# Curve-shaped token mixing, latent attention and a top-2 expert layer

A Trainium2 kernel in raw Bass, and a series of changes to it. Each change is traced through the code, then its result is given.

The kernel runs in two parts, `front` and `experts`, and every engine follows its own program with semaphores as the only order between engines. `front` handles eight batches in sixteen attention turns: it normalises tokens, builds queries and keys as three stacked pieces in `qs` and `ks`, takes scores, exponentials and values, routes each token to two experts, and scatters its rows into `slot_rows` by indirect DMA. The rows from `MROW` up in `qs` and `ks` carry the row maxima and the value -1.0, so that the shifted scores subtract the maximum inside the matmul. `experts` walks sixteen units, one per expert and choice, with weights and activations split into a high and a low part, GELU on ScalarE, and an accumulating indirect DMA back into `out`. Buffers such as `row`, `xr`, `yo` and the split weights are reused in rotation, and counts such as `sent`, `added`, `y_sb` and `w_split` say when a slot is free.

## The kernel

This version passes the check below. Parts that the changes do not touch are left out, as marked.

~~~python
from contextlib import ExitStack
import numpy as np
import concourse.bass as bass
from concourse import mybir
F32 = mybir.dt.float32
F32R = mybir.dt.float32r
BF16 = mybir.dt.bfloat16
I32 = mybir.dt.int32
U32 = mybir.dt.uint32
ALU = mybir.AluOpType
ACT = mybir.ActivationFunctionType
AX_X = mybir.AxisListType.X
P = 128
B = 8
NT = 3
T = NT * P
DIM = 256
KC = DIM // P
LAT = 64
HEADS = 16
HD = DIM // HEADS
HALF = HEADS // 2
CH = 3
PTS = 16
E = 8
TOPK = 2
FFN = 1024
FC = FFN // P
TILES = B * NT
CAP = TILES * P // E
CT = CAP // P
SLOTS = TOPK * E * CAP
EPS = 1e-5
SCALE = 1.0 / np.sqrt(HD)
MASKED = -1.0e30
Q_PARTS = (0, 0, 0, 1, 1, 2)
K_PARTS = (0, 1, 2, 0, 1, 0)
MROW = len(Q_PARTS) * HD
MPARTS = 2
SROWS = MROW + MPARTS
GH = 4
BANK_TILES = ((0, 2), (1,))
NW = KC * FFN
TOKENS = B * T
OUT_ROWS = TOKENS + P
ROW = DIM + 4
ROUTER_STEPS = 29
RANK_STEP = 14
FAR = float(1 << 20)
NPRM = 9 + 3 + 48 + 48 + 3 + 1 + DIM
MAT_UK = KC * P + KC * DIM
MAT_WO = MAT_UK + 2 * DIM
NMAT = MAT_WO + KC * DIM + KC * E
def rows_to_all(ap, n):
    return bass.AP(tensor=ap.tensor, offset=ap.offset, ap=[[0, P], [1, n]])
def build(nc, x, txt, params, mats, w1, w2, out):
    slot_rows = nc.dram_tensor("slot_rows", [SLOTS, ROW], F32, kind="Internal").ap()
    with ExitStack() as ctx:
        def sb(name, shape, dt=F32, where=None):
            return (where or ctx).enter_context(nc.sbuf_tensor(name, shape, dt))
        banks = [ctx.enter_context(nc.psum_tensor(f"bank{i}", [P, 512], F32)) for i in range(2)]
        s_bank = ctx.enter_context(nc.psum_tensor("s_bank", [P, 3, 512], F32))
        t_bank = ctx.enter_context(nc.psum_tensor("t_bank", [P, 3, 512], F32))
        ident = sb("ident", [P, P])
        wr = [sb(f"wr{i}", [P, NW]) for i in range(2)]
        w_in = [ctx.enter_context(nc.semaphore(f"w_in{i}")) for i in range(2)]
        sent = [ctx.enter_context(nc.semaphore(f"sent{q}")) for q in range(2)]
        sent_last = ctx.enter_context(nc.semaphore("sent_last"))
        res_out = ctx.enter_context(nc.semaphore("res_out"))
# ... lines 70 to 73 left out
def front(nc, common, wr, w_in, routed, x, txt, params, mats, w1, w2, slot_rows, out):
    ident, banks, s_bank, t_bank, sb = common
    sent, sent_last, res_out = routed
    IT = NT - 1
    W = DIM
    KE = TOPK * E
    NG = 2
    FIRST, LAST = -1, 2 * B + 4
    def live(b):
        return 0 <= b < B
    def turn_live(n):
        return 0 <= n < 2 * B
    def late(b):
        return 2 <= b < B
    with ExitStack() as own:
        def buf(name, shape, dt=F32):
            return sb(name, shape, dt, own)
        def sem(name):
            return own.enter_context(nc.semaphore(name))
# ... lines 93 to 106 left out
        slope_t = prm[:, 60:108]
        conv_t = prm[:, 108:111]
        convb_t = prm[:, 111:112]
        curve_w = buf("curve_w", [P, CH * PTS])
        minus_s = buf("minus_s", [P, CH])
        warm = buf("warm", [P, NT])
        mat = buf("mat", [P, NMAT])
        dkv = mat[:, 0:KC * P].rearrange("p (c n) -> p c n", c=KC)
        uq = mat[:, KC * P:KC * P + KC * DIM].rearrange("p (c n) -> p c n", c=KC)
        uk = mat[:, MAT_UK:MAT_UK + DIM]
        uv = mat[:, MAT_UK + DIM:MAT_WO]
        wo = mat[:, MAT_WO:MAT_WO + KC * DIM].rearrange("p (c n) -> p c n", c=KC)
        rw = mat[:, MAT_WO + KC * DIM:NMAT].rearrange("p (c e) -> p c e", c=KC)
# ... lines 120 to 142 left out
        tri = buf("tri", [P, P], BF16)
        ones = buf("ones", [P, P], BF16)
        iota_i = buf("iota_i", [P, TOPK, E], I32)
        base_i = buf("base_i", [P, TOPK, E], I32)
        iota_e = buf("iota_e", [P, TOPK, E])
        base = buf("base", [P, TOPK, E])
        token = buf("token", [P, TILES + 1], I32)
        empty = buf("empty", [P, 1, ROW])
        stats2 = buf("stats2", [P, NT, 6])
        mv2 = buf("mv2", [P, NT, 2])
        ve2 = buf("ve2", [P, NT])
        rstd2 = buf("rstd2", [P, NT])
        row = [buf(f"row{q}", [P, NT, ROW]) for q in range(2)]
        rowT = buf("rowT", [P, KC, T])
# ... lines 157 to 173 left out
        slot_f = buf("slot_f", [P, NT, TOPK])
        slot_i = [buf(f"slot_i{q}", [P, NT, TOPK], I32) for q in range(2)]
        consts = sem("consts")
        masks = sem("masks")
        ones_made = sem("ones_made")
        minus_made = sem("minus_made")
        curve_made = sem("curve_made")
        warm_made = sem("warm_made")
        stack_soft = sem("stack_soft")
        routes_ready = sem("routes_ready")
        prm_in = sem("prm_in")
        mats_in = sem("mats_in")
        rest_in = sem("rest_in")
# ... lines 187 to 247 left out
        C = banks[1]
        OVER = 2 * B
        M = [banks[0], t_bank[:, 2, :]]
        M_b = banks[0][:, :].bitcast(BF16)
        NL = len(Q_PARTS) + len(K_PARTS)
        AT = (0, T + P, T)
        PIECES = 4
        def logit_bank(b):
            return C[:, T:T + NT * E] if b < B - 2 else s_bank[:, 0, 0:NT * E]
        def rank_bank(b):
            return C[:, T:T + NT * KE] if b < B - 2 else s_bank[:, 1, 0:NT * KE]
        def project_bank(b, k):
            return s_bank[:, 2, :] if b == B - 1 and k else M[0]
        def rows_bank(b, c):
            return M[1] if b == B - 1 and c else M[0]
        EARLY = 2
        EARLY_ORDER = (((0, 0), (1, 0), (2, 0), (0, 1), (1, 1), (3, 0), (0, 2), (1, 2), (2, 1), (3, 1), (2, 2), (3, 2)),
                       tuple((k, i) for half in ((0, 1), (2, 3)) for i in range(3) for k in half))
        EARLY_BANKS = (("s0", "s1", "s2", "t0"), (1, "C", 1, "C"))
        def bank_of(key):
            if key == "C":
                return C
            return M[key] if key in (0, 1) else (s_bank if key[0] == "s" else t_bank)[:, int(key[1]), :]
        def qk_step(b, k, stage):
            return 12 * b + (EARLY_ORDER[b].index((k, stage)) if b < EARLY else 3 * k + stage) + 1
        def part_made(b, k, stage):
            if b == 0:
                mine = [(kk, i) for kk, i in EARLY_ORDER[0] if kk % 2 == k % 2]
                return (part_dve if k % 2 else part_sb), mine.index((k, stage)) + 1
            return part_sb, qk_step(b, k, stage) - 6
        def part_key(b, k):
            return EARLY_BANKS[b][k] if b < EARLY else 1
        def stack_count(b, half):
            return 16 * (NL * (b + 1) - (len(K_PARTS) if half == 0 else 0))
        def stack(queue, b, k, stage, landed=None):
            half, s = k // 2, k % 2
            dst = (ks if s else qs)[b % 2][half]
            queue.wait_ge(*part_made(b, k, stage))
            if b >= 2 and stage == 0:
                queue.wait_ge(t_ready, 12 * (2 * (b - 2) + half + 1))
            for at, piece in enumerate(K_PARTS if s else Q_PARTS):
                if piece == stage:
                    queue.dma_start(dst[at * HD:(at + 1) * HD], part[k][stage][:, :]).then_inc(landed or stack_in[half], 16)
        block = own.enter_context(nc.Block())
        @block.sync
        def _(sp):
            def load_x(b):
                if b >= 2:
                    sp.wait_ge(g_step, 6 * (b - 2) + 6)
                sp.dma_start(xin[b % 2].rearrange("p c j w -> p (c j w)"), x[b]).then_inc(x_in[b % 2], 16)
            def empty_rows(i):
                if i == 0:
                    sp.wait_ge(empty_made, 3)
                    sp.dma_start(out[TOKENS:OUT_ROWS, :], empty[:, 0, 0:DIM]).then_inc(zeroed, 16)
                share = SLOTS // P // PIECES
                flat = slot_rows.rearrange("(a p) d -> p a d", p=P)
                sp.dma_start(flat[:, i * share:(i + 1) * share, :],
                             empty[:, :, :].to_broadcast([P, share, ROW])).then_inc(zeroed, 16)
            def store(b):
                if b < B - 1:
                    sp.wait_ge(res_done, b + 1)
                else:
                    sp.wait_ge(res_last, 1)
                sp.dma_start(out[b * T:(b + 1) * T, :].rearrange("(t p) d -> p t d", p=P),
                             hid[:, b, :, :]).then_inc(res_out, 16)
# ... lines 313 to 355 left out
            for i in range(2):
                sp.wait_ge(w_in[i], 16)
            sp.wait_ge(zeroed, 16 * (PIECES + 1))
        @block.gpsimd
        def _(pool):
            pool.memset(ident[:, :], 0.0).then_inc(consts, 1)
            pool.memset(eps_t[:, :], EPS).then_inc(consts, 1)
            pool.memset(neg_half[:, :], -0.5).then_inc(consts, 1)
            pool.wait_ge(consts, 3)
            pool.affine_select(out=ident[:, :], in_=ident[:, :], compare_op=ALU.not_equal, fill=1.0, base=0,
                               pattern=[[-1, P]], channel_multiplier=1).then_inc(consts, 1)
            pool.wait_ge(consts, 4)
            pool.tensor_copy(ident_b[:, :], ident[:, :]).then_inc(consts, 1)
            pool.memset(minus_b[:, :], 0.0).then_inc(masks, 1)
            pool.memset(mask_q[:, :], 0.0).then_inc(masks, 1)
            pool.memset(mask_k[:, :], 0.0).then_inc(masks, 1)
            pool.wait_ge(masks, 3)
            pool.affine_select(out=minus_b[:, :], in_=minus_b[:, :], compare_op=ALU.not_equal, fill=-1.0, base=0,
                               pattern=[[-1, P]], channel_multiplier=1).then_inc(masks, 1)
            pool.affine_select(out=mask_q[:, :], in_=mask_q[:, :], compare_op=ALU.is_ge, fill=MASKED, base=0,
                               pattern=[[-1, P]], channel_multiplier=1).then_inc(masks, 1)
            pool.affine_select(out=mask_k[:, :], in_=mask_k[:, :], compare_op=ALU.is_ge, fill=MASKED, base=0,
                               pattern=[[1, P]], channel_multiplier=-1).then_inc(masks, 1)
            pool.wait_ge(prm_in, 16)
            pool.tensor_scalar(minus_s[:, :], shift_t.rearrange("p (c n) -> p c n", c=CH)[:, :, 0], -1.0, None,
                               ALU.mult).then_inc(shifts_made, 1)
            for c in range(CH):
                pool.tensor_scalar(curve_w[:, c * PTS:(c + 1) * PTS], slope_t[:, c * PTS:(c + 1) * PTS],
                                   conv_t[:, c:c + 1], None, ALU.mult).then_inc(curve_made, 1)
            pool.memset(empty[:, :, :], 0.0).then_inc(empty_made, 1)
            pool.iota(token[:, :], pattern=[[P, TILES + 1]], base=0, channel_multiplier=1).then_inc(empty_made, 1)
            pool.wait_ge(empty_made, 2)
            pool.tensor_copy(empty[:, 0, DIM:DIM + 1].bitcast(I32), token[:, TILES:TILES + 1]).then_inc(empty_made, 1)
            pool.wait_ge(empty_made, 3)
            for q in range(2):
                pool.memset(vb[q][:, :, :, HD:2 * HD], 1.0).then_inc(ones_made, 1)
            pool.wait_ge(ones_made, 2)
            pool.memset(ks[0][0][MROW:SROWS, :, :], -1.0).then_inc(minus_made, 1)
            pool.wait_ge(minus_made, 1)
            def rstds(b):
                pool.wait_ge(var_done, NT * b + NT)
                pool.tensor_tensor(ve[:, :], mv[:, :, 1], eps_t[:, :], ALU.add).then_inc(ve_done, 1)
                pool.wait_ge(ve_done, b + 1)
                pool.tensor_tensor(rstd[:, :], ve[:, :], neg_half[:, :], ALU.pow).then_inc(rstd_done, 1)
            def rstds2(b):
                pool.wait_ge(var2_done, NT * b + NT)
                pool.tensor_tensor(ve2[:, :], mv2[:, :, 1], eps_t[:, :], ALU.add).then_inc(ve2_done, 1)
                pool.wait_ge(ve2_done, b + 1)
                pool.tensor_tensor(rstd2[:, :], ve2[:, :], neg_half[:, :], ALU.pow).then_inc(rstd2_done, 1)
            def residual(b):
                pool.wait_ge(row_done, (NT + 1) * b + NT + 1)
                pool.tensor_tensor(hid[:, b, :, :], hid[:, b, :, :],
                                   bias.rearrange("p (o d) -> p o d", o=1).to_broadcast([P, NT, DIM]),
                                   ALU.add).then_inc(res_done, 1)
            def send(b):
                q = b % 2
                pool.wait_ge(slot_done, b + 1)
                for k in range(TOPK):
                    for t in range(NT):
                        pool.indirect_dma_start(
                            out=slot_rows, out_offset=bass.IndirectOffsetOnAxis(ap=slot_i[q][:, t, k:k + 1], axis=0),
                            in_=row[q][:, t, :], in_offset=None, bounds_check=SLOTS - 1,
                            oob_is_err=False).then_inc(sent_last if b == B - 1 and k else sent[q], 16)
            rstds(0)
            pool.wait_ge(rstd_done, 1)
            for q, h in ((0, 1), (1, 0), (1, 1)):
                pool.memset(ks[q][h][MROW:SROWS, :, :], -1.0).then_inc(minus_made, 1)
            pool.wait_ge(minus_made, 4)
            pool.memset(tri[:, :], 1.0).then_inc(routes_ready, 1)
            pool.memset(ones[:, :], 1.0).then_inc(routes_ready, 1)
            pool.memset(seen[:, :, :], 0.0).then_inc(routes_ready, 1)
            pool.iota(iota_i[:, :, :], pattern=[[0, TOPK], [1, E]], base=0,
                      channel_multiplier=0).then_inc(routes_ready, 1)
            pool.iota(base_i[:, :, :], pattern=[[E * CAP, TOPK], [CAP, E]], base=0,
                      channel_multiplier=0).then_inc(routes_ready, 1)
            for q in range(2):
                pool.memset(row[q][:, :, DIM + 1 + TOPK:ROW], 0.0).then_inc(routes_ready, 1)
            pool.wait_ge(routes_ready, 7)
            pool.affine_select(out=tri[:, :], in_=tri[:, :], compare_op=ALU.is_gt, fill=0.0, base=0,
                               pattern=[[1, P]], channel_multiplier=-1).then_inc(routes_ready, 1)
            pool.tensor_copy(iota_e[:, :, :], iota_i[:, :, :]).then_inc(routes_ready, 1)
            pool.tensor_copy(base[:, :, :], base_i[:, :, :]).then_inc(routes_ready, 1)
            for i in range(3):
                stack(pool, 0, 1, i, stack_soft)
            rstds(1)
            for n in range(FIRST, LAST):
                b = n // 2
                if n % 2 == 0:
                    if live(b + 2):
                        rstds(b + 2)
                else:
                    if live(b - 1):
                        rstds2(b - 1)
                    if b == 2:
                        pool.wait_ge(zeroed, 16 * (PIECES + 1))
                    if live(b - 2):
                        send(b - 2)
                    if b == 1:
                        pool.wait_ge(prm_in, 16)
                    if live(b - 1) and b < B:
                        residual(b - 1)
        @block.tensor
        def _(pe):
            last = {}
            def scores(n, p, grp):
                b, half = n // 2, n % 2
                m = 4 * n + p
                if p == 0 and grp == 0:
                    pe.wait_ge(stack_in[half], stack_count(b, half))
                    if n == 0:
                        pe.wait_ge(stack_soft, 16 * len(K_PARTS))
                if m == 0 and grp == 0:
                    for i in range(3):
# ... lines 469 to 479 left out
            def shifted_scores(n, p, unit):
                b, half = n // 2, n % 2
                at = 3 * (4 * n + p) + unit
                if p % 2 == 0 and unit == 0:
                    pe.wait_ge(m_in[p // 2], 16 * MPARTS * (n + 1))
                    if n == 0 and p == 0:
                        pe.wait_ge(ones_made, 2)
                        pe.wait_ge(minus_made, 4)
                if at < 2:
                    release(f"t{at}")
                else:
                    pe.wait_ge(exp_done, at - 1)
                q, k = qs[b % 2][half], ks[b % 2][half]
                bank = t_bank[:, at % 2, :]
# ... lines 494 to 499 left out
            def maxima(n, grp):
                G = NG * n + grp
                pe.wait_ge(m_part, MPARTS * (G + 1))
                take(0, mT_sb, G + 1)
                for j in range(NT):
# ... lines 505 to 507 left out
            def release(bank):
                for done, value in last.get(bank, ()):
                    pe.wait_ge(done, value)
            def take(bank, reader, count):
                release(bank)
                last[bank] = [(reader, count)]
            def join(bank, reader, count):
                last[bank].append((reader, count))
            def values(n, grp):
                G = NG * n + grp
                b, half = n // 2, n % 2
                pe.wait_ge(exp_done, 3 * (4 * n + 2 * grp + 2))
                if half == 0 and grp == 0:
                    pe.wait_ge(v_sb, 2 * b + 2)
# ... lines 522 to 528 left out
            def contexts_back(n, grp, beside):
                G = NG * n + grp
# ... lines 531 to 538 left out
            def contexts_out(n, bank):
                pe.wait_ge(cxn_done, NG * n + NG)
                take(bank, cn_sb, n + 1)
                for j in range(NT):
                    mm = pe.transpose(M[bank][:, j * P:(j + 1) * P], cxn[n % 2][:, j, :], ident[:, :])
                mm.then_inc(cnT_ps, 1)
# ... lines 545 to 553 left out
            def tokens_back(b, c, bank):
                pe.wait_ge(xn_done, NT * b + NT)
                take(bank, xnT_sb, KC * b + c + 1 if b else KC)
                for t in range(NT):
                    mm = pe.transpose(M[bank][:, t * P:(t + 1) * P], xn[:, t, c * P:(c + 1) * P], ident[:, :])
                mm.then_inc(xnT_ps, 1)
            def latents(b, bank):
                pe.wait_ge(xnT_sb, KC * b + KC)
                take(bank, ckv_sb, b + 1)
                for c in range(KC):
                    mm = pe.matmul(bank_of(bank)[:, 0:T], dkv[:, c, :], xnT[:, c, :], start=(c == 0), stop=(c == KC - 1))
                mm.then_inc(ckv_ps, 1)
            def query_key(b, k, stage):
                half, s = k // 2, k % 2
                cols = slice(half * P, (half + 1) * P)
# ... lines 569 to 579 left out
                else:
                    pe.wait_ge(*part_made(b, k, stage - 1))
                    mm = pe.matmul(dst, minus_b[:, :], part[k][stage - 1][:, :], start=False, stop=True,
                                   skip_group_check=True)
                mm.then_inc(qk_ps, 1)
            def token_values(b, i, bank):
                take(bank, v_sb, 2 * b + i + 1)
                for at, t in enumerate((0, 1) if i == 0 else (2,)):
                    mm = pe.matmul(M[bank][:, at * DIM:(at + 1) * DIM], ckvT[:, t * P:(t + 1) * P], uv[:, :],
                                   start=True, stop=True)
                mm.then_inc(v_ps, 1)
            def rows_back(b, c):
                pe.wait_ge(row_done, (NT + 1) * b + NT)
                take(1 if b == B - 1 and c else 0, rowT_sb, KC * b + c + 1)
                for t in range(NT):
                    mm = pe.transpose(rows_bank(b, c)[:, t * P:(t + 1) * P], row[b % 2][:, t, c * P:(c + 1) * P], ident[:, :])
                mm.then_inc(rowT_ps, 1)
            def route_key(b):
                return "C" if b < B - 2 else "late"
# ... lines 599 to 607 left out
            def ranks(b):
# ... lines 609 to 616 left out
                mm.then_inc(rank_ps, 1)
            def turning(count):
                for _ in range(count):
                    pe.matmul(t_bank[:, 1, 0:P], ident_b[:, :], ident_b[:, :], start=True, stop=True)
            pe.wait_ge(consts, 5)
            pe.wait_ge(masks, 6)
            pe.wait_ge(relu_done, CH)
            turning(56)
            for c in range(KC):
                tokens_back(0, c, c)
            pe.wait_ge(mats_in, 16)
            pe.wait_ge(prepared, 1)
            latents(0, "C")
            for k, stage in EARLY_ORDER[0]:
# ... lines 631 to 736 left out
        @block.scalar
        def _(act):
            act.dma_start(prm[:, :], rows_to_all(params, NPRM)).then_inc(prm_in, 16)
            act.dma_start(hid[:, 0, NT - 1, :], txt[0]).then_inc(text_in[0], 16)
            act.wait_ge(consts, 3)
            act.activation(warm[:, :], eps_t[:, :], ACT.Identity).then_inc(warm_made, 1)
            def exps(n, p, unit):
                at = 3 * (4 * n + p) + unit
                if unit == 0 and p % 2 == 0 and n:
                    act.wait_ge(pv_done, NG * (n - 1) + p // 2 + 1)
                act.wait_ge(t_ready, at + 1)
                bank = t_bank[:, at % 2, :]
                if unit == 1:
                    ins = act.activation(pt[:, p, :, AT[1]:2 * T], bank.rearrange("p (i c) -> p i c", i=2), ACT.Exp)
                else:
                    ins = act.activation(pt[:, p, unit // 2, 0:AT[1]], bank, ACT.Exp)
                ins.then_inc(exp_done, 1)
            def maxima(n, grp):
                act.wait_ge(mT_ps, NG * n + grp + 1)
                if n:
                    act.wait_ge(m_in[grp], 16 * MPARTS * n)
                act.activation(mT[:, grp, :], M_b[0:MPARTS * GH, 0:T], ACT.Copy).then_inc(mT_sb, 1)
            def max_rows(n, grp):
                act.wait_ge(mT_sb, NG * n + grp + 1)
                for a in range(MPARTS):
                    act.dma_start(qs[(n // 2) % 2][n % 2][MROW + a:MROW + a + 1, grp * GH:(grp + 1) * GH, :],
                                  mT[a * GH:(a + 1) * GH, grp, :]).then_inc(m_in[grp], 16)
            def contexts(n, grp):
                G = NG * n + grp
                act.wait_ge(pv_done, G + 1)
                if G >= 2:
                    act.wait_ge(cxT_ps, G - 1)
                act.activation(cx[:, grp, :], C[:, 0:T], ACT.Copy).then_inc(cx_sb, 1)
            def contexts_out(n, bank):
                act.wait_ge(cnT_ps, n + 1)
                if n >= 2:
                    act.wait_ge(wo_ps, 2 * (n // 2))
                act.activation(cn[:, n % 2, :], M[bank][:, 0:T], ACT.Copy).then_inc(cn_sb, 1)
# ... lines 775 to 789 left out
            def tokens_back(b, c, bank):
                act.wait_ge(xnT_ps, KC * b + c + 1)
                act.activation(xnT[:, c, :], M[bank][:, 0:T], ACT.Copy).then_inc(xnT_sb, 1)
            def latents(b, bank):
                act.wait_ge(ckv_ps, b + 1)
                act.activation(ckvT[:, :], bank_of(bank)[:, 0:T], ACT.Copy).then_inc(ckv_sb, 1)
            def query_key(b, k, stage):
                act.wait_ge(qk_ps, qk_step(b, k, stage))
                if b:
                    act.wait_ge(stack_in[k // 2], stack_count(b - 1, k // 2))
                    if b == 1 and k == 1:
                        act.wait_ge(stack_soft, 16 * len(K_PARTS))
                act.activation(part[k][stage][:, :], bank_of(part_key(b, k))[:, 0:T],
                               ACT.Copy).then_inc(part_sb, 1)
            def token_values(b, i, bank):
# ... lines 805 to 808 left out
                src = M[bank][:, 0:(2 - i) * DIM].rearrange("p (t h d) -> p t h d", h=HEADS, d=HD)
                act.activation(vb[b % 2][:, tiles, :, 0:HD], src, ACT.Copy).then_inc(v_sb, 1)
            def rows_back(b, c):
                act.wait_ge(rowT_ps, KC * b + c + 1)
                act.activation(rowT[:, c, :], rows_bank(b, c)[:, 0:T], ACT.Copy).then_inc(rowT_sb, 1)
            def gates(b):
                act.wait_ge(shift_done, b + 1)
                act.activation(expd[:, :, :], shifted[:, :, :], ACT.Exp).then_inc(gate_exp, 1)
# ... lines 817 to 912 left out
        def _(dve):
            steps = [0]
            def then(ins, last=True):
                steps[0] += 1
                ins.then_inc(step, 1)
                if last:
                    dve.wait_ge(step, steps[0])
# ... lines 920 to 925 left out
            def split_high(n, grp):
                G = NG * n + grp
# ... lines 928 to 931 left out
            def split_low(n, grp):
                dve.wait_ge(m_part, MPARTS * (NG * n + grp) + 1)
                dve.tensor_tensor(ms[:, grp, :, 1, :], mx[:, grp, :, :], ms[:, grp, :, 0, :],
                                  ALU.subtract).then_inc(m_part, 1)
            def reciprocals(n, grp):
                dve.wait_ge(cxT_ps, NG * n + grp + 1)
                sums = C[:, 0:T].rearrange("p (j h c) -> p j h c", j=NT, h=GH)[:, :, :, HD]
                dve.reciprocal(rs[:, grp, :, :], sums).then_inc(rs_done, 1)
# ... lines 940 to 947 left out
            def residual(b, k):
                dve.wait_ge(wo_ps, 2 * b + k + 1)
                tiles = slice(0, 2) if k == 0 else slice(2, 3)
                src = project_bank(b, k)[:, 0:(2 - k) * DIM].rearrange("p (t d) -> p t d", d=DIM)
                dve.tensor_tensor(hid[:, b, tiles, :], hid[:, b, tiles, :], src, ALU.add).then_inc(hid_add, 1)
# ... lines 953 to 1009 left out
            def norms2(b):
                dve.wait_ge(hid_add, 2 * b + 2)
                for t in range(NT):
                    dve.bn_stats(stats2[:, t, :], hid[:, b, t, :]).then_inc(ln2_step, 1)
# ... lines 1014 to 1084 left out
            def tokens_back(b, c, bank):
                dve.wait_ge(xnT_ps, KC * b + c + 1)
                dve.tensor_copy(xnT[:, c, :], M[bank][:, 0:T]).then_inc(xnT_sb, 1)
            def keys(b, k, stage):
                dve.wait_ge(qk_ps, qk_step(b, k, stage))
                dve.tensor_copy(part[k][stage][:, :], bank_of(part_key(b, k))[:, 0:T]).then_inc(part_dve, 1)
            def last_residual(b):
                dve.wait_ge(row_done, (NT + 1) * b + NT + 1)
                dve.tensor_tensor(hid[:, b, :, :], hid[:, b, :, :],
                                  bias.rearrange("p (o d) -> p o d", o=1).to_broadcast([P, NT, DIM]),
                                  ALU.add).then_inc(res_last, 1)
            dve.wait_ge(prm_in, 16)
            dve.tensor_reduce(flag_f[:, 0:1], slope_t[0:1, :].rearrange("p (c n) -> p c n", c=CH)[:, :, 1:PTS],
                              mybir.AxisListType.XY, ALU.max, apply_absolute_value=True).then_inc(passed, 1)
            dve.wait_ge(passed, 1)
            dve.tensor_scalar(flag_i[:, :], flag_f[:, 0:1], 0.0, None, ALU.not_equal).then_inc(passed, 1)
            dve.wait_ge(passed, 2)
            more_points = dve.value_load(flag_i[0:1, 0:1], min_val=0, max_val=1)
            for i in range(6):
                colours(0, i)
            dve.wait_ge(mats_in, 16)
            dve.tensor_scalar(uq, uq, float(SCALE), None, ALU.mult).then_inc(prepared, 1)
            dve.wait_ge(curve_made, CH)
            curve(0)
# ... lines 1109 to 1204 left out
def weight_layouts(w1, w2, e):
    return w1[e].rearrange("(c p) f -> p c f", p=P), w2[e].rearrange("(c p) d -> p c d", p=P)
def experts(nc, common, wr, w_in, routed, w1, w2, slot_rows, out):
    ident, banks, s_bank, t_bank, sb = common
    sent, sent_last, res_out = routed
    U = TOPK * E
    NX = 4
    with ExitStack() as own:
        def buf(name, shape, dt=F32):
            return sb(name, shape, dt, own)
        def sem(name):
            return own.enter_context(nc.semaphore(name))
# ... lines 1217 to 1231 left out
        w_high = [sem(f"w_high{i}") for i in range(2)]
        h_ps = sem("h_ps")
        gelu_done = sem("gelu_done")
        hl_done = sem("hl_done")
        y_ps = sem("y_ps")
        y_sb = sem("y_sb")
        added = sem("added")
        h_banks = [t_bank[:, 0, 0:CAP], t_bank[:, 1, 0:CAP], t_bank[:, 2, 0:CAP]]
        NH = len(h_banks)
        x_banks = s_bank[:, 0:KC, 0:CAP]
        y_banks = [banks[0][:, 0:DIM], banks[1][:, 0:DIM], s_bank[:, KC, 0:DIM]]
        ROWS_AT = 4
        PIECE = 256
        PIECES = [slice(at, at + PIECE) for at in range(0, NW, PIECE)]
        def steps(u):
            return FC * u
        def last_in_bank(u, f):
            if f >= NH:
                return steps(u) + f - NH
            return steps(u - 1) + max(g for g in range(FC) if g % NH == f % NH)
        block = own.enter_context(nc.Block())
        def rows_of(dram, u):
            return dram.rearrange("(s t p) d -> s p t d", t=CT, p=P)[(u % TOPK) * E + u // TOPK]
        @block.sync
        def _(sp):
            def load_rows(u):
                sp.dma_start(xr[u % NX][:, :, :], rows_of(slot_rows, u)).then_inc(x_in[u % NX], 16)
            def load_weights(e, i):
                w = weight_layouts(w1, w2, e)[i]
                sp.wait_ge(w_split[i], 2 * e)
                sp.dma_start(wr[i][:, :].rearrange("p (c f) -> p c f", f=w.shape[2]), w).then_inc(w_in[i], 16)
            sp.wait_ge(sent[0], 16 * (B // 2) * NT * TOPK)
            sp.wait_ge(sent[1], 16 * ((B // 2) * NT * TOPK - NT))
            load_rows(0)
            sp.wait_ge(sent_last, 16 * NT)
            for u in range(1, NX):
                load_rows(u)
            for i in range(2):
                load_weights(1, i)
            for u in range(U):
                i, e = u % 2, u // 2 + 2
                if e < E:
                    load_weights(e, i)
                if u + NX < U:
                    sp.wait_ge(added, 16 * CT * (u + 1))
                    load_rows(u + NX)
        @block.gpsimd
        def _(pool):
            def split(e, i):
                q = e % 2
                pool.wait_ge(w_in[i], 16 * (e + 1))
                if e >= 2:
                    if i == 0:
                        pool.wait_ge(h_ps, steps(TOPK * (e - 1)))
                    else:
                        pool.wait_ge(y_ps, CT * TOPK * (e - 1))
                for cols in PIECES:
                    pool.tensor_copy(wh[i][q][:, cols], wr[i][:, cols]).then_inc(w_high[i], 1)
                pool.wait_ge(w_high[i], len(PIECES) * e)
                for cols in PIECES:
                    m = pool.tensor_tensor(wl[i][q][:, cols], wr[i][:, cols], wh[i][q][:, cols].bitcast(F32),
                                           ALU.subtract)
                m.then_inc(w_split[i], 2)
            def add_rows(u):
                pool.wait_ge(y_sb, CT * (u + 1))
                if u:
                    pool.wait_ge(added, 16 * CT * u)
                else:
                    pool.wait_ge(res_out, 16 * B)
                for t in range(CT):
                    pool.indirect_dma_start(
                        out=out, out_offset=bass.IndirectOffsetOnAxis(
                            ap=xr[u % NX][:, t, DIM:DIM + 1].bitcast(I32), axis=0),
                        in_=yo[u % TOPK][:, t, :], in_offset=None, bounds_check=OUT_ROWS - 1,
                        compute_op=ALU.add).then_inc(added, 16)
            pool.wait_ge(w_first[1], 2)
            pool.tensor_tensor(wl[1][0][:, :], wr[1][:, :], wh[1][0][:, :].bitcast(F32),
                               ALU.subtract).then_inc(w_split[1], 2)
            split(1, 0)
            split(1, 1)
            for u in range(U):
                if u:
                    add_rows(u - 1)
                e = (u + 3) // 2
                if u and e < E:
                    split(e, 1 - u % 2)
            add_rows(U - 1)
            pool.wait_ge(added, 16 * CT * U)
        @block.scalar
        def _(act):
            def rows(u):
                act.wait_ge(x_ps, u + 1)
                if u >= 2:
                    act.wait_ge(h_ps, steps(u - 1))
                act.activation(xh[u % TOPK][:, :, :], x_banks, ACT.Copy).then_inc(xh_done, 1)
            def hidden(u, f):
                at = steps(u) + f
                act.wait_ge(h_ps, at + 1)
                act.activation(hh[:, f, :], h_banks[f % NH], ACT.Gelu_apprx_tanh)
                if at >= 2:
                    act.wait_ge(hl_done, at - 1)
                act.activation(h[f % 2][:, :], h_banks[f % NH], ACT.Gelu_apprx_tanh).then_inc(gelu_done, 1)
            def results(u):
                k = u % TOPK
                if u >= TOPK:
                    act.wait_ge(added, 16 * CT * (u - 1))
                for t in range(CT):
                    act.wait_ge(y_ps, CT * u + t + 1)
                    act.activation(yo[k][:, t, :], y_banks[t], ACT.Copy,
                                   scale=xr[u % NX][:, t, DIM + 1 + k:DIM + 2 + k]).then_inc(y_sb, 1)
            def first_high(i):
                act.wait_ge(w_in[i], 16)
                for half in range(2):
                    cols = slice(half * NW // 2, (half + 1) * NW // 2)
                    act.activation(wh[i][0][:, cols], wr[i][:, cols], ACT.Copy).then_inc(w_first[i], 1)
            first_high(0)
            rows(0)
            first_high(1)
            rows(1)
            for f in range(FC):
                hidden(0, f)
            for u in range(U):
                for f in range(FC):
                    if u + 1 < U and f < FC - 1:
                        hidden(u + 1, f)
                    if u + 2 < U and f == ROWS_AT:
                        rows(u + 2)
                results(u)
                if u + 1 < U:
                    hidden(u + 1, FC - 1)
        @block.vector
        def _(dve):
            def rows(u):
                dve.wait_ge(xh_done, u + 1)
                dve.tensor_tensor(xl[u % TOPK][:, :, :], x_banks, xh[u % TOPK][:, :, :].bitcast(F32),
                                  ALU.subtract).then_inc(xl_done, 1)
            def hidden(u, f):
                at = steps(u) + f
                dve.wait_ge(gelu_done, at + 1)
                dve.tensor_tensor(hl[:, f, :], h[f % 2][:, :], hh[:, f, :].bitcast(F32),
                                  ALU.subtract).then_inc(hl_done, 1)
            for half in range(2):
                cols = slice(half * NW // 2, (half + 1) * NW // 2)
                dve.wait_ge(w_first[0], half + 1)
                dve.tensor_tensor(wl[0][0][:, cols], wr[0][:, cols], wh[0][0][:, cols].bitcast(F32),
                                  ALU.subtract).then_inc(w_split[0], 1)
            rows(0)
            rows(1)
            for f in range(FC):
                hidden(0, f)
            for u in range(U):
                for f in range(FC):
                    if u + 1 < U:
                        hidden(u + 1, f)
                    if u + 2 < U and f == ROWS_AT:
                        rows(u + 2)
        @block.tensor
        def _(pe):
            def transpose_rows(u):
                rows = xr[u % NX]
                pe.wait_ge(x_in[u % NX], 16 * (u // NX + 1))
                if u:
                    pe.wait_ge(xl_done, u)
                for t in range(CT):
                    for c in range(KC):
                        m = pe.transpose(s_bank[:, c, t * P:(t + 1) * P], rows[:, t, c * P:(c + 1) * P], ident[:, :])
                m.then_inc(x_ps, 1)
            def hidden(u, f):
                q, k = (u // TOPK) % 2, u % TOPK
                w1h, w1l = (w[0][q][:, :].rearrange("p (c f) -> p c f", c=KC) for w in (wh, wl))
                cols = slice(f * P, (f + 1) * P)
                if f == 0:
                    pe.wait_ge(xl_done, u + 1)
                    pe.wait_ge(w_split[0], 2 * (u // TOPK) + 2)
                if last_in_bank(u, f) >= 0:
                    pe.wait_ge(gelu_done, last_in_bank(u, f) + 1)
                parts = [(w, xx, c) for c in range(KC) for w, xx in ((w1h, xh[k]), (w1h, xl[k]), (w1l, xh[k]))]
                for i, (w, xx, c) in enumerate(parts):
                    m = pe.matmul(h_banks[f % NH], w[:, c, cols], xx[:, c, :], start=(i == 0),
                                  stop=(i == len(parts) - 1))
                m.then_inc(h_ps, 1)
            def result(u, f):
                q = (u // TOPK) % 2
                w2h, w2l = (w[1][q][:, :].rearrange("p (c d) -> p c d", c=FC) for w in (wh, wl))
                if f == 0:
                    pe.wait_ge(w_split[1], 2 * (u // TOPK) + 2)
                pe.wait_ge(hl_done, steps(u) + f + 1)
                for t in range(CT):
                    rows = slice(t * P, (t + 1) * P)
                    if f == 0 and u:
                        pe.wait_ge(y_sb, CT * (u - 1) + t + 1)
                    for i, (hx, w) in enumerate(((hh, w2h), (hh, w2l), (hl, w2h))):
                        m = pe.matmul(y_banks[t], hx[:, f, rows], w[:, f, :], start=(f == 0 and i == 0),
                                      stop=(f == FC - 1 and i == 2))
                    if f == FC - 1:
                        m.then_inc(y_ps, 1)
            transpose_rows(0)
            transpose_rows(1)
            for f in range(FC):
                hidden(0, f)
            for u in range(U):
                for f in range(FC):
                    result(u, f)
                    if u + 1 < U:
                        hidden(u + 1, f)
                    if u + 2 < U and f == ROWS_AT:
                        transpose_rows(u + 2)
_TOK = ("ccm", "ccm_bias", "shifts", "slopes", "conv_w", "conv_b")
def laid_out(inputs):
    def by_rows(a, cols=None):
        a = np.asarray(a)
        rows = KC * P
        wide = np.zeros((rows, cols or a.shape[1]), a.dtype)
        wide[:a.shape[0], :a.shape[1]] = a
        return wide.reshape(KC, P, -1).transpose(1, 0, 2).reshape(P, -1)
    def of(name):
        return np.asarray(inputs[f"L0_{name}"])
    x = np.asarray(inputs["x"]).reshape(B, NT - 1, P, DIM, CH).transpose(0, 2, 4, 1, 3).reshape(B, P, -1)
    params = np.concatenate([of(f"tok_{n}").ravel() for n in _TOK] + [of("ffn_bias").ravel()])
    def by_depth(a):
        return a.reshape(-1, 2, HALF, HD).transpose(0, 1, 3, 2).reshape(-1, DIM)
    up = np.zeros((P, 2 * DIM), x.dtype)
    up[:LAT] = np.concatenate([by_depth(of("attn_W_UK")), of("attn_W_UV")], axis=1)
    mats = np.concatenate([by_rows(of("attn_W_DKV"), P), by_rows(by_depth(of("attn_W_UQ"))), up, by_rows(of("attn_W_O")),
                           by_rows(of("ffn_router_w"))], axis=1)
    return {"x": x, "txt": inputs["txt"], "params": params, "mats": mats, "w1": of("ffn_w1"), "w2": of("ffn_w2")}
def kernel(**inputs):
# ... lines 1459 to 1462 left out
    for name, data in laid_out(inputs).items():
        a = np.ascontiguousarray(data)
        arrays[f"in_{name}"] = a
        args.append(nc.dram_tensor(f"in_{name}", a.shape, mybir.dt.from_np(a.dtype), kind="ExternalInput").ap())
    out = nc.dram_tensor("out", (OUT_ROWS, DIM), F32, kind="ExternalOutput").ap()
# ... lines 1468 to 1470 left out
~~~

## The check

Each version is built for the chip and then run in the instruction-level simulator with its race detector on. The run must end, and the outputs must be finite and agree with the reference within bounds. A version can fail by a data race (a PSUM bank conflict among them), a semaphore race, a deadlock, NaN or inf, wrong values, a read of memory that it has not written, or a refusal by the build. The simulator fills memory that was never written with NaN and refuses most reads of bytes that still belong to an earlier tile.

## Change 1, to the kernel above

~~~diff
--- before.py
+++ after.py
@@ -110,6 +110,7 @@
         curve_w = buf("curve_w", [P, CH * PTS])
         minus_s = buf("minus_s", [P, CH])
         warm = buf("warm", [P, NT])
+        less = buf("less", [P, MPARTS * HALF * T // P], BF16)
         mat = buf("mat", [P, NMAT])
         dkv = mat[:, 0:KC * P].rearrange("p (c n) -> p c n", c=KC)
         uq = mat[:, KC * P:KC * P + KC * DIM].rearrange("p (c n) -> p c n", c=KC)
@@ -177,6 +178,7 @@
         masks = sem("masks")
         ones_made = sem("ones_made")
         minus_made = sem("minus_made")
+        minus_in = sem("minus_in")
         curve_made = sem("curve_made")
         warm_made = sem("warm_made")
         stack_soft = sem("stack_soft")
@@ -287,7 +289,7 @@
                 queue.wait_ge(t_ready, 12 * (2 * (b - 2) + half + 1))
             for at, piece in enumerate(K_PARTS if s else Q_PARTS):
                 if piece == stage:
-                    queue.dma_start(dst[at * HD:(at + 1) * HD], part[k][stage][:, :]).then_inc(landed or stack_in[half], 16)
+                    queue.dma_start(dst[at:MROW:len(Q_PARTS)], part[k][stage][:, :]).then_inc(landed or stack_in[half], 16)
         block = own.enter_context(nc.Block())
         @block.sync
         def _(sp):
@@ -366,6 +368,7 @@
                                pattern=[[-1, P]], channel_multiplier=1).then_inc(consts, 1)
             pool.wait_ge(consts, 4)
             pool.tensor_copy(ident_b[:, :], ident[:, :]).then_inc(consts, 1)
+            pool.memset(less[:, :], -1.0).then_inc(minus_made, 1)
             pool.memset(minus_b[:, :], 0.0).then_inc(masks, 1)
             pool.memset(mask_q[:, :], 0.0).then_inc(masks, 1)
             pool.memset(mask_k[:, :], 0.0).then_inc(masks, 1)
@@ -390,8 +393,6 @@
             for q in range(2):
                 pool.memset(vb[q][:, :, :, HD:2 * HD], 1.0).then_inc(ones_made, 1)
             pool.wait_ge(ones_made, 2)
-            pool.memset(ks[0][0][MROW:SROWS, :, :], -1.0).then_inc(minus_made, 1)
-            pool.wait_ge(minus_made, 1)
             def rstds(b):
                 pool.wait_ge(var_done, NT * b + NT)
                 pool.tensor_tensor(ve[:, :], mv[:, :, 1], eps_t[:, :], ALU.add).then_inc(ve_done, 1)
@@ -407,20 +408,16 @@
                 pool.tensor_tensor(hid[:, b, :, :], hid[:, b, :, :],
                                    bias.rearrange("p (o d) -> p o d", o=1).to_broadcast([P, NT, DIM]),
                                    ALU.add).then_inc(res_done, 1)
-            def send(b):
-                q = b % 2
-                pool.wait_ge(slot_done, b + 1)
-                for k in range(TOPK):
-                    for t in range(NT):
-                        pool.indirect_dma_start(
-                            out=slot_rows, out_offset=bass.IndirectOffsetOnAxis(ap=slot_i[q][:, t, k:k + 1], axis=0),
-                            in_=row[q][:, t, :], in_offset=None, bounds_check=SLOTS - 1,
-                            oob_is_err=False).then_inc(sent_last if b == B - 1 and k else sent[q], 16)
+            def send(b, i):
+                q, (k, t) = b % 2, divmod(i, NT)
+                pool.indirect_dma_start(
+                    out=slot_rows, out_offset=bass.IndirectOffsetOnAxis(ap=slot_i[q][:, t, k:k + 1], axis=0),
+                    in_=row[q][:, t, :], in_offset=None, bounds_check=SLOTS - 1,
+                    oob_is_err=False).then_inc(sent_last if b == B - 1 and k else sent[q], 16)
+            def paced(n, p):
+                if turn_live(n):
+                    pool.wait_ge(exp_done, 3 * (4 * n + p) + 1)
             rstds(0)
-            pool.wait_ge(rstd_done, 1)
-            for q, h in ((0, 1), (1, 0), (1, 1)):
-                pool.memset(ks[q][h][MROW:SROWS, :, :], -1.0).then_inc(minus_made, 1)
-            pool.wait_ge(minus_made, 4)
             pool.memset(tri[:, :], 1.0).then_inc(routes_ready, 1)
             pool.memset(ones[:, :], 1.0).then_inc(routes_ready, 1)
             pool.memset(seen[:, :, :], 0.0).then_inc(routes_ready, 1)
@@ -441,19 +438,36 @@
             for n in range(FIRST, LAST):
                 b = n // 2
                 if n % 2 == 0:
+                    if live(b - 3) and n <= OVER:
+                        paced(n, 0)
+                        send(b - 3, 3)
+                        paced(n, 1)
+                        send(b - 3, 4)
                     if live(b + 2):
                         rstds(b + 2)
+                    if live(b - 3) and n <= OVER:
+                        paced(n, 3)
+                        send(b - 3, 5)
                 else:
                     if live(b - 1):
                         rstds2(b - 1)
                     if b == 2:
                         pool.wait_ge(zeroed, 16 * (PIECES + 1))
                     if live(b - 2):
-                        send(b - 2)
+                        pool.wait_ge(slot_done, b - 1)
+                        send(b - 2, 0)
+                        paced(n, 2)
+                        send(b - 2, 1)
+                    if live(b - 2) and n > OVER:
+                        for i in range(2, TOPK * NT):
+                            send(b - 2, i)
                     if b == 1:
                         pool.wait_ge(prm_in, 16)
                     if live(b - 1) and b < B:
                         residual(b - 1)
+                    if live(b - 2) and n < OVER:
+                        paced(n, 3)
+                        send(b - 2, 2)
         @block.tensor
         def _(pe):
             last = {}
@@ -484,7 +498,7 @@
                     pe.wait_ge(m_in[p // 2], 16 * MPARTS * (n + 1))
                     if n == 0 and p == 0:
                         pe.wait_ge(ones_made, 2)
-                        pe.wait_ge(minus_made, 4)
+                        pe.wait_ge(minus_in, 16 * 4)
                 if at < 2:
                     release(f"t{at}")
                 else:
@@ -621,7 +635,7 @@
             pe.wait_ge(consts, 5)
             pe.wait_ge(masks, 6)
             pe.wait_ge(relu_done, CH)
-            turning(56)
+            turning(64)
             for c in range(KC):
                 tokens_back(0, c, c)
             pe.wait_ge(mats_in, 16)
@@ -740,6 +754,10 @@
             act.dma_start(hid[:, 0, NT - 1, :], txt[0]).then_inc(text_in[0], 16)
             act.wait_ge(consts, 3)
             act.activation(warm[:, :], eps_t[:, :], ACT.Identity).then_inc(warm_made, 1)
+            act.wait_ge(minus_made, 1)
+            for q in range(2):
+                for h in range(2):
+                    act.dma_start(ks[q][h][MROW:SROWS, :, :].rearrange("r h t -> r (h t)"), less[:, :]).then_inc(minus_in, 16)
             def exps(n, p, unit):
                 at = 3 * (4 * n + p) + unit
                 if unit == 0 and p % 2 == 0 and n:
~~~

The change fills the -1 rows of `ks` by DMA from a new buffer `less`, strides the rows that `stack` writes, splits `send` into paced single pieces, and lengthens `turning`. Two things are to be checked: whether every piece of each batch is sent exactly once, before `row` and `slot_i` are rewritten, and whether `minus_in` at 64 orders all `ks` fills before `shifted_scores` reads them.

`send(b, i)` issues one indirect DMA with `q, (k, t) = b % 2, divmod(i, NT)`. Batch c has pieces 0, 1 and 2 in turn 2c + 5 while that is below `OVER` = 16, which holds for c = 0 to 5, and pieces 3, 4 and 5 in turn 2c + 6, which is 16 for c = 5 and meets `n <= OVER`. Batches 6 and 7 fall in turns 17 and 19, where `range(2, TOPK * NT)` sends the other four. The k-major order and the 16 per piece are kept, so a count of `sent[q]` stands for the same finished reads of `row` and `slot_i`; the totals are 384, 336 and 48. The largest value in `paced` is 190, within the 192 increments of `exp_done`.

`less` holds 128 * 48 = 6144 values, the size of two `ks` rows of 8 * 384. Its memset raises `minus_made` to 1 before ScalarE issues four DMAs of 16 each. `minus_in` is 64 only when all four have landed, and TensorE waits for it before the first `shifted_scores`. The fills write rows 96 and 97; `stack` writes rows below `MROW` = 96. With the memsets at partition 96 gone, the `pow` of `rstds(0)` and the memset of `tri` both start at partition 0, so each Q7 core follows its own writes and the removed waits are not needed between them.

Verdict: it passes the check.

Result: the version passed the check.

## Change 2, on top of change 1

~~~diff
--- before.py
+++ after.py
@@ -42,7 +42,7 @@
 BANK_TILES = ((0, 2), (1,))
 NW = KC * FFN
 TOKENS = B * T
-OUT_ROWS = TOKENS + P
+OUT_ROWS = TOKENS + TOPK * P
 ROW = DIM + 4
 ROUTER_STEPS = 29
 RANK_STEP = 14
@@ -147,8 +147,8 @@
         base_i = buf("base_i", [P, TOPK, E], I32)
         iota_e = buf("iota_e", [P, TOPK, E])
         base = buf("base", [P, TOPK, E])
-        token = buf("token", [P, TILES + 1], I32)
-        empty = buf("empty", [P, 1, ROW])
+        token = buf("token", [P, TILES + TOPK], I32)
+        empty = buf("empty", [P, TOPK, ROW])
         stats2 = buf("stats2", [P, NT, 6])
         mv2 = buf("mv2", [P, NT, 2])
         ve2 = buf("ve2", [P, NT])
@@ -300,11 +300,12 @@
             def empty_rows(i):
                 if i == 0:
                     sp.wait_ge(empty_made, 3)
-                    sp.dma_start(out[TOKENS:OUT_ROWS, :], empty[:, 0, 0:DIM]).then_inc(zeroed, 16)
-                share = SLOTS // P // PIECES
+                    sp.dma_start(out[TOKENS:OUT_ROWS, :].rearrange("(k p) d -> p k d", p=P),
+                                 empty[:, :, 0:DIM]).then_inc(zeroed, 16)
+                share, k = SLOTS // P // PIECES, i * TOPK // PIECES
                 flat = slot_rows.rearrange("(a p) d -> p a d", p=P)
                 sp.dma_start(flat[:, i * share:(i + 1) * share, :],
-                             empty[:, :, :].to_broadcast([P, share, ROW])).then_inc(zeroed, 16)
+                             empty[:, k:k + 1, :].to_broadcast([P, share, ROW])).then_inc(zeroed, 16)
             def store(b):
                 if b < B - 1:
                     sp.wait_ge(res_done, b + 1)
@@ -386,9 +387,9 @@
                 pool.tensor_scalar(curve_w[:, c * PTS:(c + 1) * PTS], slope_t[:, c * PTS:(c + 1) * PTS],
                                    conv_t[:, c:c + 1], None, ALU.mult).then_inc(curve_made, 1)
             pool.memset(empty[:, :, :], 0.0).then_inc(empty_made, 1)
-            pool.iota(token[:, :], pattern=[[P, TILES + 1]], base=0, channel_multiplier=1).then_inc(empty_made, 1)
+            pool.iota(token[:, :], pattern=[[P, TILES + TOPK]], base=0, channel_multiplier=1).then_inc(empty_made, 1)
             pool.wait_ge(empty_made, 2)
-            pool.tensor_copy(empty[:, 0, DIM:DIM + 1].bitcast(I32), token[:, TILES:TILES + 1]).then_inc(empty_made, 1)
+            pool.tensor_copy(empty[:, :, DIM].bitcast(I32), token[:, TILES:TILES + TOPK]).then_inc(empty_made, 1)
             pool.wait_ge(empty_made, 3)
             for q in range(2):
                 pool.memset(vb[q][:, :, :, HD:2 * HD], 1.0).then_inc(ones_made, 1)
@@ -1253,7 +1254,7 @@
         hl_done = sem("hl_done")
         y_ps = sem("y_ps")
         y_sb = sem("y_sb")
-        added = sem("added")
+        added = [sem(f"added{k}") for k in range(TOPK)]
         h_banks = [t_bank[:, 0, 0:CAP], t_bank[:, 1, 0:CAP], t_bank[:, 2, 0:CAP]]
         NH = len(h_banks)
         x_banks = s_bank[:, 0:KC, 0:CAP]
@@ -1291,7 +1292,7 @@
                 if e < E:
                     load_weights(e, i)
                 if u + NX < U:
-                    sp.wait_ge(added, 16 * CT * (u + 1))
+                    sp.wait_ge(added[u % TOPK], 16 * CT * (u // TOPK + 1))
                     load_rows(u + NX)
         @block.gpsimd
         def _(pool):
@@ -1311,17 +1312,17 @@
                                            ALU.subtract)
                 m.then_inc(w_split[i], 2)
             def add_rows(u):
-                pool.wait_ge(y_sb, CT * (u + 1))
-                if u:
-                    pool.wait_ge(added, 16 * CT * u)
-                else:
+                for k in range(TOPK if u >= TOPK else 0):
+                    pool.wait_ge(added[k], 16 * CT * (u // TOPK))
+                if u == 0:
                     pool.wait_ge(res_out, 16 * B)
                 for t in range(CT):
+                    pool.wait_ge(y_sb, CT * u + t + 1)
                     pool.indirect_dma_start(
                         out=out, out_offset=bass.IndirectOffsetOnAxis(
                             ap=xr[u % NX][:, t, DIM:DIM + 1].bitcast(I32), axis=0),
                         in_=yo[u % TOPK][:, t, :], in_offset=None, bounds_check=OUT_ROWS - 1,
-                        compute_op=ALU.add).then_inc(added, 16)
+                        compute_op=ALU.add).then_inc(added[u % TOPK], 16)
             pool.wait_ge(w_first[1], 2)
             pool.tensor_tensor(wl[1][0][:, :], wr[1][:, :], wh[1][0][:, :].bitcast(F32),
                                ALU.subtract).then_inc(w_split[1], 2)
@@ -1334,7 +1335,8 @@
                 if u and e < E:
                     split(e, 1 - u % 2)
             add_rows(U - 1)
-            pool.wait_ge(added, 16 * CT * U)
+            for k in range(TOPK):
+                pool.wait_ge(added[k], 16 * CT * E)
         @block.scalar
         def _(act):
             def rows(u):
@@ -1352,7 +1354,7 @@
             def results(u):
                 k = u % TOPK
                 if u >= TOPK:
-                    act.wait_ge(added, 16 * CT * (u - 1))
+                    act.wait_ge(added[k], 16 * CT * (u // TOPK))
                 for t in range(CT):
                     act.wait_ge(y_ps, CT * u + t + 1)
                     act.activation(yo[k][:, t, :], y_banks[t], ACT.Copy,
~~~

The change gives each of the TOPK choices its own padding rows in `out` and its own `added` semaphore, and lets `add_rows` start per tile and overlap a neighbouring unit. Two things are to be checked: whether units whose accumulating DMAs may overlap name disjoint rows of `out`, and whether each wait on `added[k]` proves the `yo` or `xr` buffer about to be rewritten is free.

Unit u reads choice `u % TOPK` of expert `u // TOPK`. `add_rows(u)` waits for `16 * CT * (u // TOPK)` on both `added[k]`, so only units 2e and 2e + 1 may overlap: two choices of one expert. A token's two choices are different experts, so their token rows are disjoint. For padding, `i * TOPK // PIECES` is 0, 0, 1, 1 and each piece covers 12 * 128 = 1536 slots, so the first 3072 slots, choice 0, name rows from 3072 and the rest name rows from 3200. `OUT_ROWS` = 3328 holds both.

`added[k]` is raised only by units of choice k, 48 per unit, and a unit's DMAs start only after the preceding unit of that choice has reached its full count. `results(u)` waits for 48 * (u // 2), every unit of that choice up to u - 2, the last reader of `yo[k]`. The sync engine waits for 48 * (u // 2 + 1), which includes unit u, before it refills `xr[u % NX]`. `y_sb` at `CT * u + t + 1` covers each source tile, and the closing 384 is eight units of 48.

Verdict: it passes the check.

Result: the version passed the check.

## Change 3, on top of change 1

~~~diff
--- before.py
+++ after.py
@@ -465,9 +465,6 @@
                         pool.wait_ge(prm_in, 16)
                     if live(b - 1) and b < B:
                         residual(b - 1)
-                    if live(b - 2) and n < OVER:
-                        paced(n, 3)
-                        send(b - 2, 2)
         @block.tensor
         def _(pe):
             last = {}
~~~

The change removes the paced `send(b - 2, 2)` that followed `residual` in odd turns before `OVER`. Two things are to be checked: whether the remaining calls of `send` still cover all TOPK * NT pieces of every batch, and whether `sent[0]`, `sent[1]` and `sent_last` reach the values for which the sync engine waits before `load_rows`.

The removed call sent piece 2, which is k = 0 and t = 2, in odd turns below `OVER` = 16. Turn 2c + 5 serves batch c, so it served batches 0 to 5. They keep pieces 0 and 1 in that turn and pieces 3, 4 and 5 in turn 2c + 6. `for i in range(2, TOPK * NT)` runs only for `n > OVER`, turns 17 and 19, batches 6 and 7. Six batches now send five of their six pieces.

Each piece adds 16. Batch 0 leaves `sent[0]` at 80, where its six reads of `row[0]` and `slot_i[0]` make 96, and batch 2 uses those buffers again; its own pieces come only after `slot_done` is 3, so they cannot supply the missing 16 first. A rewrite of `row[0]` that waits for all six reads is then held for good, and with it `rows_back(2)` at `row_done` 11 and GpSimd's `residual(2)` at 12. Even if `front` ran to its end, `sent[0]` would have 21 pieces, 336 against the 384 in `sp.wait_ge(sent[0], 16 * (B // 2) * NT * TOPK)`, and `sent[1]` would have 288 against 336. `sent_last` alone would get its 48. Only `send` raises these counts, so `load_rows(0)` is never issued, `x_in[0]` stays at 0, and TensorE cannot pass `transpose_rows(0)`.

Verdict: it deadlocks.

Result: the version deadlocked.

~~~text
DeadlockException: Deadlock detected!
simulate(): machine quiescent with 19 timeline(s) still parked — deadlock:
  core 0 I-2576: parked on SemWait { wait: SyncWait { sync_type: semaphore, id: 171, ant_name: Some("row_done"), wait_mode: sem_ge_imm, wait_value: Some(11), wait_reg: None }, receive_overhead_ns: 12 }
  core 0 I-285: parked on SemWait { wait: SyncWait { sync_type: semaphore, id: 156, ant_name: Some("t_ready"), wait_mode: sem_ge_imm, wait_value: Some(96), wait_reg: None }, receive_overhead_ns: 0 }
  core 0 I-530: parked on SemWait { wait: SyncWait { sync_type: semaphore, id: 171, ant_name: Some("row_done"), wait_mode: sem_ge_imm, wait_value: Some(12), wait_reg: None }, receive_overhead_ns: 35 }
[cut]
~~~

## Change 4, on top of change 2

~~~diff
--- before.py
+++ after.py
@@ -1430,13 +1430,13 @@
                     m = pe.matmul(h_banks[f % NH], w[:, c, cols], xx[:, c, :], start=(i == 0),
                                   stop=(i == len(parts) - 1))
                 m.then_inc(h_ps, 1)
-            def result(u, f):
+            def result(u, f, tiles=range(CT)):
                 q = (u // TOPK) % 2
                 w2h, w2l = (w[1][q][:, :].rearrange("p (c d) -> p c d", c=FC) for w in (wh, wl))
                 if f == 0:
                     pe.wait_ge(w_split[1], 2 * (u // TOPK) + 2)
                 pe.wait_ge(hl_done, steps(u) + f + 1)
-                for t in range(CT):
+                for t in tiles:
                     rows = slice(t * P, (t + 1) * P)
                     if f == 0 and u:
                         pe.wait_ge(y_sb, CT * (u - 1) + t + 1)
@@ -1449,13 +1449,15 @@
             transpose_rows(1)
             for f in range(FC):
                 hidden(0, f)
-            for u in range(U):
+            for u in range(U - 1):
                 for f in range(FC):
                     result(u, f)
-                    if u + 1 < U:
-                        hidden(u + 1, f)
+                    hidden(u + 1, f)
                     if u + 2 < U and f == ROWS_AT:
                         transpose_rows(u + 2)
+            for t in range(CT):
+                for f in range(FC):
+                    result(U - 1, f, (t,))
 _TOK = ("ccm", "ccm_bias", "shifts", "slopes", "conv_w", "conv_b")
 def laid_out(inputs):
     def by_rows(a, cols=None):
~~~

The change makes TensorE compute the last unit's results one token tile at a time, running all FC steps for a tile before the next. Two things are to be checked: whether each tile's accumulation in `y_banks[t]` starts and stops once, with `y_ps` rising in the order `results` expects, and whether `hh`, `hl` and the `w2` halves stay intact until the last tile has read them.

For unit 15 `result(U - 1, f, (t,))` runs f = 0 to 7 for one t before the next. `start` is true only at f = 0, i = 0 and `stop` only at f = 7, i = 2, so each `y_banks[t]` has one group of 24 matmuls. The three targets are `banks[0]`, `banks[1]` and `s_bank[:, KC, 0:DIM]`, three different banks, so ScalarE may read one while TensorE fills the next. `y_ps` rises to 46, 47 and 48 in the order of t, the values `results(15)` takes in turn. Each tile's f = 0 still waits for `y_sb` at 43 + t, the evacuation of unit 14.

The loop over `range(U - 1)` ends with `hidden(15, 7)`, the last matmul group that feeds `hh` and `hl`, so unit 15's eight columns are not rewritten. Tile 0 waits for `hl_done` from 121 to 128; tiles 1 and 2 find these met. Unit 15 belongs to expert 7, whose `w2` halves lie in `wh[1][1]` and `wl[1][1]`; `split` runs only for `e < E` = 8, so 7 is their last writer.

Verdict: it passes the check.

Result: the version passed the check.

## Change 5, on top of change 1

~~~diff
--- before.py
+++ after.py
@@ -1311,12 +1311,12 @@
                                            ALU.subtract)
                 m.then_inc(w_split[i], 2)
             def add_rows(u):
-                pool.wait_ge(y_sb, CT * (u + 1))
-                if u:
-                    pool.wait_ge(added, 16 * CT * u)
+                if u >= TOPK:
+                    pool.wait_ge(added, 16 * CT * TOPK * (u // TOPK))
                 else:
                     pool.wait_ge(res_out, 16 * B)
                 for t in range(CT):
+                    pool.wait_ge(y_sb, CT * u + t + 1)
                     pool.indirect_dma_start(
                         out=out, out_offset=bass.IndirectOffsetOnAxis(
                             ap=xr[u % NX][:, t, DIM:DIM + 1].bitcast(I32), axis=0),
@@ -1428,13 +1428,13 @@
                     m = pe.matmul(h_banks[f % NH], w[:, c, cols], xx[:, c, :], start=(i == 0),
                                   stop=(i == len(parts) - 1))
                 m.then_inc(h_ps, 1)
-            def result(u, f):
+            def result(u, f, tiles=range(CT)):
                 q = (u // TOPK) % 2
                 w2h, w2l = (w[1][q][:, :].rearrange("p (c d) -> p c d", c=FC) for w in (wh, wl))
                 if f == 0:
                     pe.wait_ge(w_split[1], 2 * (u // TOPK) + 2)
                 pe.wait_ge(hl_done, steps(u) + f + 1)
-                for t in range(CT):
+                for t in tiles:
                     rows = slice(t * P, (t + 1) * P)
                     if f == 0 and u:
                         pe.wait_ge(y_sb, CT * (u - 1) + t + 1)
@@ -1447,13 +1447,15 @@
             transpose_rows(1)
             for f in range(FC):
                 hidden(0, f)
-            for u in range(U):
+            for u in range(U - 1):
                 for f in range(FC):
                     result(u, f)
-                    if u + 1 < U:
-                        hidden(u + 1, f)
+                    hidden(u + 1, f)
                     if u + 2 < U and f == ROWS_AT:
                         transpose_rows(u + 2)
+            for t in range(CT):
+                for f in range(FC):
+                    result(U - 1, f, (t,))
 _TOK = ("ccm", "ccm_bias", "shifts", "slopes", "conv_w", "conv_b")
 def laid_out(inputs):
     def by_rows(a, cols=None):
~~~

The change lets `add_rows` issue per tile and overlap two units while keeping one `added` semaphore, and reorders the last unit's results by tile. Two things are to be checked: whether accumulating DMAs that may overlap name disjoint rows of `out`, padding rows included, and whether the `added` counts awaited by `results` and `load_rows` identify the unit whose buffer is reused.

For u of 2 or more `add_rows(u)` waits for 96 * (u // 2), so units 2e and 2e + 1 may be in flight together. They are two choices of one expert, and a token's two choices are different experts, so their token rows are disjoint. Their padding is shared: `token[:, TILES:TILES + 1]` gives row `TOKENS` + p to empty slots of both choices. Those rows have weight 0.0, so a lost addition there changes no value.

`added` is one count for all units. Unit 0 raises it by three times 16. `add_rows(1)` takes the `res_out` branch and then waits only on `y_sb`, so its DMAs may complete beside unit 0's. The sync engine asks for 48 at u = 0 before `load_rows(4)` refills `xr[0]`. Two DMAs of unit 0 and one of unit 1 also make 48, while the third of unit 0 still takes its indices from `xr[0]`. "DMA: Bandwidth & Descriptors" in the Trainium skill says that DMAs in flight on one semaphore fill each other's count. `results(2)` asks for 48 in the same way for `yo[0]`, but it stands behind unit 2's hidden steps, and the sync engine's wait comes first.

Verdict: it fails with a semaphore race.

Result: the version failed with a semaphore race.

~~~text
SemaphoreRace: Pool (I-8112) increments semaphore 201:added from 48 to 64 and is not ordered after SP (I-7991)'s wait for it >= 48, which can be met by Pool (I-8080) (incremented it to 16), Pool (I-8084) (incremented it to 32), Pool (I-8088) (incremented it to 48) and also by Pool (I-8084) (incremented it to 32), Pool (I-8088) (incremented it to 48) and this update: on hardware the wait may pass after either.
~~~

## Change 6, to the kernel above

~~~diff
--- before.py
+++ after.py
@@ -177,6 +177,7 @@
         masks = sem("masks")
         ones_made = sem("ones_made")
         minus_made = sem("minus_made")
+        minus_in = sem("minus_in")
         curve_made = sem("curve_made")
         warm_made = sem("warm_made")
         stack_soft = sem("stack_soft")
@@ -287,7 +288,7 @@
                 queue.wait_ge(t_ready, 12 * (2 * (b - 2) + half + 1))
             for at, piece in enumerate(K_PARTS if s else Q_PARTS):
                 if piece == stage:
-                    queue.dma_start(dst[at * HD:(at + 1) * HD], part[k][stage][:, :]).then_inc(landed or stack_in[half], 16)
+                    queue.dma_start(dst[at:MROW:len(Q_PARTS)], part[k][stage][:, :]).then_inc(landed or stack_in[half], 16)
         block = own.enter_context(nc.Block())
         @block.sync
         def _(sp):
~~~

The change declares a semaphore `minus_in` and makes `stack` write each piece to every sixth row of `qs` or `ks` instead of to a contiguous block. Two things are to be checked: whether the strided slices fill all rows below MROW exactly once, and whether the rows of `qs` and `ks` still pair the same depth and the same `Q_PARTS` and `K_PARTS` pieces.

`dst[at:MROW:len(Q_PARTS)]` starts at `at` = 0 to 5 and steps 6 up to `MROW` = 96, so it names 16 rows, `HD` of them. The six residues cover rows 0 to 95 once each, and rows 96 and 97 stay with the maxima and the -1.0 values. A piece of 128 * 384 values fills 16 * 8 * 384. Only the leading dimension steps partitions, the one from which a DMA takes the partition according to "DMA: Bandwidth & Descriptors" in the Trainium skill. Each DMA still adds 16, so `stack_count` and `stack_soft` keep their values.

Depth d of the piece at position `at` lands in row `at + 6 * d`. The same line serves `qs` and `ks`, and `K_PARTS` and `Q_PARTS` both have six entries. Row r therefore holds depth r // 6 of piece `Q_PARTS[r % 6]` in `qs` and the same depth of piece `K_PARTS[r % 6]` in `ks`. A matmul sums over partitions, pairing row r with row r, so the same 96 products are added in another order. `minus_in` is declared and has no user.

Verdict: it passes the check.

Result: the version passed the check.

## Change 7, to the kernel above

~~~diff
--- before.py
+++ after.py
@@ -390,8 +390,6 @@
             for q in range(2):
                 pool.memset(vb[q][:, :, :, HD:2 * HD], 1.0).then_inc(ones_made, 1)
             pool.wait_ge(ones_made, 2)
-            pool.memset(ks[0][0][MROW:SROWS, :, :], -1.0).then_inc(minus_made, 1)
-            pool.wait_ge(minus_made, 1)
             def rstds(b):
                 pool.wait_ge(var_done, NT * b + NT)
                 pool.tensor_tensor(ve[:, :], mv[:, :, 1], eps_t[:, :], ALU.add).then_inc(ve_done, 1)
~~~

The change removes the GpSimd memset of `ks[0][0][MROW:SROWS, :, :]` and the wait on `minus_made` that followed it. Two things are to be checked: whether those rows of `ks[0][0]` are written before `shifted_scores` reads them, and whether the remaining increments bring `minus_made` to the value 4 for which GpSimd and TensorE wait.

After the removal, the loop `for q, h in ((0, 1), (1, 0), (1, 1))` fills rows 96 and 97 of three of the four `ks` buffers. `stack` writes only rows below `MROW` = 96, and `max_rows` writes into `qs`. The two rows of `ks[0][0]` are thus left without the fill that the removed memset gave them, and `shifted_scores` of turn 0 would take unwritten bytes. That is a fault of its own, but `pe.wait_ge(minus_made, 4)` comes before the read.

`minus_made` is raised once per memset of these rows, now three times. GpSimd issues the three and then stands at `pool.wait_ge(minus_made, 4)` with the count at 3. The fourth increment was the removed line, and everything else GpSimd would do lies behind the wait. `stack(pool, 0, 1, i, stack_soft)` is not reached, so `stack_soft` stays at 0 while `scores` in turn 0 wants 96. `rstds(1)` is not reached, so `rstd_done` stays at 1 and batch 1 has no `rstd`. Each engine that depends on these counts stops in turn.

Verdict: it deadlocks.

Result: the version deadlocked.

~~~text
DeadlockException: Deadlock detected!
simulate(): machine quiescent with 18 timeline(s) still parked — deadlock:
  core 0 I-447: parked on SemWait { wait: SyncWait { sync_type: semaphore, id: 109, ant_name: Some("minus_made"), wait_mode: sem_ge_imm, wait_value: Some(4), wait_reg: None }, receive_overhead_ns: 35 }
  core 0 I-448: parked on DeviceAcquire { device: Engine { engine: Pool, component: WAIT_STAGE }, role: OTHER, parts: DeviceParts { mask: 65535, mode: 0 } }
  core 0 I-449: parked on DeviceAcquire { device: Engine { engine: Pool, component: WAIT_STAGE }, role: OTHER, parts: DeviceParts { mask: 65535, mode: 0 } }
  core 0 I-450: parked on DeviceAcquire { device: Engine { engine: Pool, component: WAIT_STAGE }, role: OTHER, parts: DeviceParts { mask: 65535, mode: 0 } }
[cut]
~~~

## Change 8, to the kernel above

~~~diff
--- before.py
+++ after.py
@@ -417,10 +417,8 @@
                             in_=row[q][:, t, :], in_offset=None, bounds_check=SLOTS - 1,
                             oob_is_err=False).then_inc(sent_last if b == B - 1 and k else sent[q], 16)
             rstds(0)
-            pool.wait_ge(rstd_done, 1)
             for q, h in ((0, 1), (1, 0), (1, 1)):
                 pool.memset(ks[q][h][MROW:SROWS, :, :], -1.0).then_inc(minus_made, 1)
-            pool.wait_ge(minus_made, 4)
             pool.memset(tri[:, :], 1.0).then_inc(routes_ready, 1)
             pool.memset(ones[:, :], 1.0).then_inc(routes_ready, 1)
             pool.memset(seen[:, :, :], 0.0).then_inc(routes_ready, 1)
~~~

The change removes two GpSimd waits, on `rstd_done` after `rstds(0)` and on `minus_made` after the three memsets of `ks` rows. Two things are to be checked: whether the reads of `ve` and `rstd` from batch 0 are ordered before `rstds(1)` rewrites them, and whether `shifted_scores` still waits for all four `minus_made` increments before reading the `ks` rows.

`rstds(1)` rewrites `ve` behind `var_done` at 6 and behind `pool.wait_ge(routes_ready, 7)`, which later 128-partition memsets and iotas raise. Each core runs its instructions in order, so batch 0's `pow` has read `ve` by then; the removed `rstd_done` wait ordered only GpSimd after itself. For the `ks` rows, 1 + 3 memsets still bring `minus_made` to 4, and `pe.wait_ge(minus_made, 4)` stands.

`rstds(0)` ends with the `pow` that writes `rstd` on 128 partitions, where core 6 serves 96 to 111. The memset of `ks[0][1][MROW:SROWS, :, :]` now follows at once. It starts at partition 96, so its two rows fall to core 0, whose reach includes 96 to 111. "GPSIMD Engine Reference" in the Trainium skill says that consecutive Pool instructions are no barrier between Q7 cores. Core 0 finishes partitions 0 to 15 of the `pow` and starts the memset while core 6 may still write `rstd`: two cores write in the same group of 16 partitions unordered, which the check refuses although the bytes differ. The memset of `tri` behind `ks[1][1]` repeats the fault, later in the queue.

Verdict: it fails with a data race.

Result: the version failed with a data race.

~~~text
RaceCondition: Serialization hazard (Pool instruction with Q7 core 6 writing SBUF partitions 96-111 then Pool instruction with Q7 core 0 writing SBUF partitions 96-111): the earlier instruction is Pool instruction #28 and engine Pool is only synchronized with Pool instructions through #27 when the current instruction issues; two Q7 cores both reading, or both writing, the same 16 SBUF partitions at the same time can corrupt data and hang the Pool engine (seen on trn2 hardware). Make the Pool engine wait for the earlier instruction's completion before it issues the current one.
Earlier instruction:
I-443 :  PL TensorTensor wait:S[ve_done]>=1 out=[dt.float32@rstd_set:[[3, 128], [1, 3]]] in=[dt.float32@ve_set:[[3, 128], [1, 3]], dt.float32@neg_half_set:[[3, 128], [1, 3]]] op=AluOpType.pow  update:S[rstd_done]++1
Current instruction:
[cut]
~~~
